# A change to a kernel

A Trainium2 kernel in raw Bass. Each change is traced through the code before it is run; then its result is given, and at the end why.

## The inputs

The reference program's inputs, by name, type and shape:

~~~text
x: float32 [16, 256, 128]
ctx_768: float32 [16, 64, 96]
mask_1x1xSxS2_bk0: bool [1, 1, 256, 64]
g_xattn: float32 [4]
g_ffn: float32 [4]
L0_xattn_Wq: float32 [128, 512]
L0_xattn_Wk: float32 [96, 512]
L0_xattn_Wv: float32 [96, 512]
L0_xattn_Wo: float32 [512, 128]
L0_xattn_bo: float32 [128]
L0_ffn_gate_w: float32 [8, 128]
L0_ffn_down_w: float32 [8, 64, 128]
L0_ffn_down_b: float32 [8, 64]
L0_ffn_up_w: float32 [8, 128, 64]
L0_ffn_up_b: float32 [8, 128]
L1_xattn_wq: float32 [128, 128]
L1_xattn_bq: float32 [128]
L1_xattn_wk: float32 [96, 128]
L1_xattn_bk: float32 [128]
L1_xattn_wv: float32 [96, 128]
L1_xattn_bv: float32 [128]
L1_xattn_wo: float32 [128, 128]
L1_xattn_bo: float32 [128]
L1_ffn_router_w: float32 [128, 8]
L1_ffn_router_b: float32 [8]
L1_ffn_we_gate: float32 [8, 128, 128]
L1_ffn_we_up: float32 [8, 128, 128]
L1_ffn_we_down: float32 [8, 128, 128]
L2_xattn_Wq: float32 [128, 1024]
L2_xattn_Wk: float32 [96, 1024]
L2_xattn_Wv: float32 [96, 1024]
L2_xattn_Wo: float32 [1024, 128]
L2_xattn_bo: float32 [128]
L2_ffn_gate_w: float32 [8, 128]
L2_ffn_gate_bias: float32 [8]
L2_ffn_w1: float32 [8, 128, 128]
L2_ffn_w3: float32 [8, 128, 128]
L2_ffn_w2: float32 [8, 128, 128]
L2_ffn_sw1: float32 [256, 128]
L2_ffn_sw3: float32 [256, 128]
L2_ffn_sw2: float32 [128, 256]
L3_xattn_ln_gamma: float32 [128]
L3_xattn_ln_beta: float32 [128]
L3_xattn_Wq: float32 [128, 1024]
L3_xattn_Wkv: float32 [96, 2048]
L3_xattn_Wo: float32 [1024, 128]
L3_xattn_bo: float32 [128]
L3_ffn_clip_x: float32 [1]
L3_ffn_clip_down: float32 [1]
L3_ffn_w_gate: float32 [352, 128]
L3_ffn_w_up: float32 [352, 128]
L3_ffn_w_down: float32 [128, 352]
~~~

## The kernel

This version passes the check below. Parts that the changes do not touch are left out, as marked.

~~~python
from collections import namedtuple
from contextlib import ExitStack
import concourse.bass as bass
from concourse import mybir
F32 = mybir.dt.float32
BF16 = mybir.dt.bfloat16
F32R = mybir.dt.float32r
U8 = mybir.dt.uint8
I32 = mybir.dt.int32
ALU = mybir.AluOpType
ACT = mybir.ActivationFunctionType
AX = mybir.AxisListType
ds = bass.ds
P = 128
BATCHES = 16
SEQ = 256
D = 128
KEYS = 64
DC = 96
TILES = BATCHES * SEQ // P
BANK = 512
# ... lines 22 to 24 left out
BN = 64
# ... lines 26 to 30 left out
class Layer:
    def __init__(self, l, H, dh, K, before):
        self.l, self.H, self.dh, self.K, self.scale = l, H, dh, K, dh ** -0.5
# ... lines 34 to 37 left out
        self.fill0 = BATCHES * sum(b.halves for b in before)
        self.small = dh < KEYS
        self.gfill0 = BATCHES * sum(b.halves for b in before if not b.small)
# ... lines 41 to 43 left out
for _l, (_heads, _dh, _rows) in enumerate([(8, 64, DC), (16, 8, DC + 1), (16, 64, DC), (16, 64, DC)]):
# ... lines 45 to 53 left out
RG = 8
SLOT = 2 * P
CAP = SPARSE * P + SLOT
SLOTS = 2 * SPARSE * P // SLOT + EXPERTS - 1
# ... lines 58 to 69 stand in the diff
assert P * FILLS * FILL_X == SORTED * ROW and P * FILLS * FILL_Y == SORTED * D
DenseStep = namedtuple("DenseStep", "k g e half opens closes a")
def dense_steps(l):
# ... lines 73 to 93 left out
class Signals:
    def __init__(self, sem):
# ... lines 96 to 100 left out
        self.attn_w_loaded = sem("attn_w_loaded")
# ... lines 102 to 106 left out
        self.consts2 = sem("consts2")
        self.half_heads_made = sem("half_heads_made")
        self.tg_made = sem("tg_made")
        self.ctxT_done = sem("ctxT_done")
        self.ctxT_evac = sem("ctxT_evac")
        self.ctx_ones = sem("ctx_ones")
        self.mn_done = sem("mn_done")
# ... lines 114 to 119 stand in the diff
        self.wq1_copied = sem("wq1_copied")
        self.q1_done = sem("q1_done")
        self.q1_evac = sem("q1_evac")
# ... lines 123 to 150 left out
        self.ctx_b_done = sem("ctx_b_done")
# ... lines 152 to 154 left out
        self.v_evac = sem("v_evac")
# ... lines 156 to 170 left out
        self.router_done = sem("router_done")
# ... lines 172 to 196 left out
        self.route_step = sem("route_step")
# ... lines 198 to 263 left out
def flamingo_program(nc, io):
    with ExitStack() as ctx:
        def sb(name, shape, dt=F32):
            return ctx.enter_context(nc.sbuf_tensor(name, shape, dt))
        def ps(name, shape, dt=F32):
            return ctx.enter_context(nc.psum_tensor(name, shape, dt))
        def sem(name):
            return ctx.enter_context(nc.semaphore(name))
        S = [ps("S0", [P, 1024]), ps("S1", [P, 1024])]
        PT = ps("PT", [P, 1024])
        GV = ps("GV", [P, BANK])
        OX = ps("OX", [P, BANK])
# ... lines 276 to 281 left out
        ctxT = sb("ctxT", [P, BATCHES * KEYS])
        arena = sb("arena", [P, 12288])
        probs = arena[:, 0:4096].rearrange("p (n c) -> p n c", n=4)
        G = arena[:, 4096:8192].rearrange("p (n c) -> p n c", n=4)
        V = arena[:, 8192:10240].rearrange("p (n c) -> p n c", n=2)
        wq_in = arena[:, 10240:11264]
        wk_in = arena[:, 11264:12032]
        ctx_in = arena[:, 8192:8192 + 8 * DC].rearrange("p (n d) -> p n d", n=8)
        wv_in = sb("wv_in", [P, 768])
        wo_in = sb("wo_in", [P, 1024])
        hid3 = arena[:, :].rearrange("p (c t) -> p c t", c=3)
        M = sb("M", [P, 16, D])
        N = sb("N", [P, 16, D])
        ctx_b = sb("ctx_b", [P, 2, KEYS])
        ident = sb("ident", [P, P])
        ident_bf = sb("ident_bf", [P, P], BF16)
        ones = sb("ones", [P, P])
# ... lines 299 to 306 left out
        bq_in = sb("bq_in", [P, 1])
        hmask = sb("hmask", [P, 16])
# ... lines 309 to 316 stand in the diff
        wq1 = M[:, 8, :]
        mask_in = sb("mask_in", [P, 2, KEYS], U8)
        mask_f = sb("mask_f", [P, 2, KEYS])
        mask_add = sb("mask_add", [P, 2, KEYS], BF16)
# ... lines 321 to 331 left out
        pT = sb("pT", [P, 2, 1024])
        wd_all = sb("wd_all", [P, EXPERTS * BN])
        qT = wd_all[:, 0:2 * P].rearrange("p (a t) -> p a t", a=2)
        wd_sel = arena[:, 2048:4096].rearrange("p (b c) -> p b c", b=BATCHES)
# ... lines 336 to 339 left out
        gwT = sb("gwT", [P, 2, 8])
        router_w = sb("router_w", [P, 8])
        router_b = sb("router_b", [P, 8])
# ... lines 343 to 364 left out
        seen = sb("seen", [P, 4, 8], BF16)
# ... lines 366 to 432 left out
        def _(sp):
            def load(dst, src, sm):
                sp.dma_start(dst, src).then_inc(sm, 16)
            def attention_weights(a):
                l = a.l
                if l:
                    sp.wait_ge(s.mn_done, a.md0)
                if l == 2:
                    sp.wait_ge(s.kT_done, 2)
                    sp.wait_ge(s.n_evac, a.mn0)
                    sp.wait_ge(s.wq1_copied, 1)
                w = a.H * a.dh
                if l == 1:
                    sp.dma_start(wq_in[:, 0:w], io["L1_xattn_wq"]).then_inc(s.attn_w_loaded, 16)
                    sp.dma_start(wk_in[0:DC, 0:w], io["L1_xattn_wk"]).then_inc(s.attn_w_loaded, 16)
                else:
                    sp.dma_start(wq_in[:, 0:w], io[f"L{l}_q_T"]).then_inc(s.attn_w_loaded, 16)
                    sp.dma_start(wk_in[:, 0:w * DC // P], io[f"L{l}_k_T"]).then_inc(s.attn_w_loaded, 16)
                    sp.dma_start(wv_in[:, 0:w * DC // P], io[f"L{l}_v_T"]).then_inc(s.attn_w_loaded, 16)
                wo = io[f"L{l}_xattn_Wo"] if l != 1 else io["L1_o_rows"]
                sp.dma_start(wo_in[:, 0:w].rearrange("p (c n) -> p c n", n=D),
# ... lines 454 to 460 stand in the diff
            load(gates_in[:, 4:8], io["g_ffn"].partition_broadcast(P), s.gates_loaded)
            load(clip_in[:, 0:1], io["L3_ffn_clip_x"].partition_broadcast(P), s.gates_loaded)
            load(clip_in[:, 1:2], io["L3_ffn_clip_down"].partition_broadcast(P), s.gates_loaded)
            load(bo_in[:, 0, :], io["L0_xattn_bo"].partition_broadcast(P), s.gates_loaded)
            for q in range(4):
                load(x[:, 8 * q:8 * q + 8, :], x_tok[:, 8 * q:8 * q + 8, :], s.x_loaded if q else s.x0_loaded)
            for l in range(1, 4):
                load(bo_in[:, l, :], io[f"L{l}_xattn_bo"].partition_broadcast(P), s.small_loaded)
            load(ln_g[:, :], io["L3_xattn_ln_gamma"].rearrange("(p a) -> p a", a=1), s.small_loaded)
            load(ln_b[:, :], io["L3_xattn_ln_beta"].rearrange("(p a) -> p a", a=1), s.small_loaded)
            load(bq_in[:, :], io["L1_xattn_bq"].rearrange("(p a) -> p a", a=1), s.small_loaded)
            load(router_b[:, :], io["L1_ffn_router_b"].partition_broadcast(P), s.small_loaded)
            load(gbias[:, :], io["L2_ffn_gate_bias"].partition_broadcast(P), s.small_loaded)
            load(gwT[:, :, :].rearrange("p a e -> p (a e)"), io["gates_T"], s.small_loaded)
            load(mask_in[:, :, :], io["mask_1x1xSxS2_bk0"].rearrange("a b (h p) k -> p (a b h) k", p=P), s.small_loaded)
            sp.wait_ge(s.consts2, 4)
            load(wd_all[:, :], io["L0_down_T"], s.f0_loaded)
            for n in range(2):
                load(wu_all[BN * n:BN * n + BN, :], io["L0_up_T"], s.f0_loaded)
# ... lines 480 to 487 left out
            zeros = q_in[:, :, :, :].rearrange("p a c d -> p (a c d)")
# ... lines 489 to 495 left out
            sp.wait_ge(s.filled, 2 * FILLS * 16)
# ... lines 497 to 510 left out
            def slots(l):
                sp.wait_ge(s.scattered1, 16 * SPARSE * l)
                sp.wait_ge(s.scattered2, 16 * SPARSE * l)
                sp.wait_ge(s.slots_step, 10 * l)
# ... lines 515 to 517 left out
                for j in range(SLOTS):
                    J = SLOTS * (l - 1) + j
                    sp.wait_ge(s.slot_y, J + 1)
                    sp.dma_start(sorted_rows(y_sorted, store_at, j), ys[:, J % Y_RING, :, :]).then_inc(s.y_stored[J % Y_RING], 16)
# ... lines 522 to 526 left out
            for g in range(GROUPS):
                n = 4 * group_at(3, g)
                sp.wait_ge(s.y_done, g + 1)
                sp.dma_start(out_tok[:, n:n + 4, :], x[:, n:n + 4, :]).then_inc(stored[g % 2], 16)
            for n in range(2):
                sp.wait_ge(stored[n], 16 * (GROUPS // 2))
        W_LOADS = [64, 144, 208, 272]
        @block.gpsimd
        def _(pool):
            pool.memset(ident[:, :], 0.0).then_inc(s.consts_made, 1)
            pool.memset(ones[:, :], 1.0).then_inc(s.consts_made, 1)
# ... lines 538 to 550 left out
            pool.wait_ge(s.consts2, 2)
            pool.tensor_copy(ident_bf[:, :], ident[:, :]).then_inc(s.consts2, 1)
            pool.affine_select(out=hmask[:, :], in_=hmask[:, :], compare_op=ALU.is_ge, fill=0.0, base=7,
                               pattern=[[8, 16]], channel_multiplier=-1).then_inc(s.consts2, 1)
            pool.wait_ge(s.consts2, 4)
            pool.tensor_tensor(half_heads[:, :], hmask[:, 0:8], hmask[:, 8:16], ALU.add).then_inc(s.half_heads_made, 1)
            def rank_constants():
                pool.memset(ones_bf[:, :], 1.0).then_inc(s.rank_consts, 1)
                pool.memset(row_d[:, :], 1.0).then_inc(s.rank_consts, 1)
                pool.memset(seen[:, :, :], 0.0).then_inc(s.rank_consts, 1)
                pool.iota(base_row[:, :, :], pattern=[[0, RG], [CAP, 8]], base=0, channel_multiplier=0,
                          allow_small_or_imprecise_dtypes=True).then_inc(s.rank_consts, 1)
# ... lines 563 to 569 left out
            def scatter(l, k, v, which=(0, 1)):
                a = ATTN[l]
                if v == 0 and 0 in which:
# ... lines 573 to 575 left out
                    pool.wait_ge(s.xn2_done, a.tile0 + RG * k + RG)
                    pool.wait_ge(s.route_step, PICK0[l] + PICK_OPS[l] * k + TAILED[l])
                    pool.wait_ge(s.pos_step, POS_OPS * (3 * (l - 1) + k + 1))
                if v == 4 and 0 in which:
                    pool.wait_ge(s.scattered1, 16 * (SPARSE * (l - 1) + RG * k + RG))
                    pool.tensor_copy(token_rows[l][:, RG * k:RG * k + RG, D:ROW], w_second[:, k, :].unsqueeze(2)).then_inc(s.second_tail, 1)
# ... lines 582 to 597 left out
            def attention(a):
                def deviations(t, r):
# ... lines 600 to 608 left out
                    if a.l != 3:
                        pool.tensor_tensor(inverse[:, r, kinds, 0], moments[:, r, kinds, 1], eps[:, :].to_broadcast(wide), ALU.add).then_inc(s.rstd_step, 1)
# ... lines 611 to 617 left out
                    pool.tensor_tensor(inverse[:, r, kinds, 1], inverse[:, r, kinds, 0], neg_half[:, :].to_broadcast(wide), ALU.pow).then_inc(s.rstd_done, 1)
                def step(t, r, i, between=None):
                    T = a.tile0 + t
                    b = 2 * i + (r + 3) // 2
                    if r % 2 == 1 and is_batch(b):
                        par = ((r + 3) // 2) % 2
                        done(pool, s.v_done, a.fill0 + a.halves * (b - 2) + a.halves - 1)
                        pool.tensor_copy(ctx_b[0:DC + 1, par, :], ctxT[0:DC + 1, ds(batch_at(a.l, b) * KEYS, KEYS)]).then_inc(s.ctx_b_done, 1)
# ... lines 626 to 681 left out
            def slots(l):
                pool.wait_ge(s.slots_step, 10 * l)
                for j in range(SLOTS):
# ... lines 685 to 689 left out
                    for n in range(2):
                        pool.tensor_copy(slot_w[:, J % 2, 2 * n:2 * n + 2, :].unsqueeze(2),
# ... lines 692 to 705 left out
            steps(pool, step)
            pool.wait_ge(s.g_done, ATTN[1].gfill0)
# ... lines 708 to 713 stand in the diff
            for b in range(0, BATCHES, 2):
                pool.load(picked, picks0[0:1, b:b + 2, :].rearrange("p b k -> p (b k)"))
# ... lines 716 to 759 left out
        def _(act):
            for q in range(2):
                act.wait_ge(s.ctxT_done, q + 1)
                act.activation(ctxT[0:DC, BANK * q:BANK * q + BANK], S[0][0:DC, BANK * q:BANK * q + BANK], ACT.Copy).then_inc(s.ctxT_evac, 1)
            def gates():
                act.wait_ge(s.gates_loaded, GATES)
                act.activation(tg[:, :], gates_in[:, :], ACT.Tanh).then_inc(s.tg_made, 1)
                act.activation(sig[:, :], clip_in[:, :], ACT.Exp, scale=-1.0).then_inc(s.sig_exp, 1)
                act.wait_ge(s.tg_made, 1)
            def prep(a, between=None):
# ... lines 770 to 772 left out
                for q in range(a.H // 8):
                    for out, banks, sm, func, scale in ((M, m_banks[q], s.m_evac, ACT.Copy, a.scale),
                                                        (N, n_banks[q], s.n_evac, ACT.Identity, tg[0:K, a.l:a.l + 1])):
                        act.wait_ge(s.m_done if out is M else s.mn_done, a.md0 + q + 1)
                        by_parity = out[0:K, 8 * q:8 * q + 8, :].rearrange("p (c e) d -> p e c d", e=2)
                        for e in range(2):
                            ins = act.activation(by_parity[:, e, :, :], banks[e][0:K, :].rearrange("p (c d) -> p c d", d=D), func, scale=scale)
                        ins.then_inc(sm, 1)
            def keys1(q):
                act.wait_ge(s.kT_done, q + 1)
# ... lines 783 to 789 stand in the diff
                k, u = (t - 12) // 8, (t - 12) % 8
                if t < 12 or k > 2:
                    return
                if (l, u) == (1, 3):
                    act.wait_ge(s.route_step, PICK0[1] + PICK_OPS[1] * k + PICKED[1])
                    act.activation(m1[:, 16:24], m2[:, 16:24], ACT.Exp).then_inc(s.route_exp, 1)
                if (l, u) == (2, 0):
# ... lines 797 to 803 stand in the diff
                    act.activation(oh1[:, 16:24, :], oh1[:, 8:16, :], ACT.Exp).then_inc(s.route_exp, 1)
            def attention(a):
                routed, rt0 = a.l in (1, 2), TILES * (a.l - 1)
                def step(t, r, i, between=None):
# ... lines 808 to 815 left out
                    if is_tile(n):
                        done(act, s.sub_done, a.tile0 + n)
                        pr = probs[:, (r + 1) % 4, 0:a.H * KEYS]
                        act.activation(pr, pr, ACT.Exp).then_inc(s.exp_done, 1)
                    n = t + 3
                    if is_tile(n):
# ... lines 822 to 826 left out
                        if a.l == 3:
                            act.activation(dst, OX[:, 0:P], ACT.Identity, scale=ln_g[:, :], bias=ln_b[:, :]).then_inc(s.xT_evac, 1)
                        else:
                            act.activation(dst, OX[:, 0:P], ACT.Copy).then_inc(s.xT_evac, 1)
                    n = t - 3
                    if is_tile(n):
                        done(act, s.xT2_done, a.tile0 + n)
                        dst = xn2T[:, (r + 1) % 2, :] if a.l == 1 and n < SPARSE else xnT[:, ds(n * P, P)]
                        act.activation(dst, OX[:, P:2 * P], ACT.Copy, accum_out=token_sum[:, ds(n, 1)] if a.l == 0 else None).then_inc(s.xT2_evac, 1)
                    if routed and is_tile(t - 4):
                        done(act, s.router_done, rt0 + t - 4)
                        act.activation(lg[:, ds(t - 4, 1), :].rearrange("p a e -> p (a e)"), OX[:, 3 * P:3 * P + 8],
                                       ACT.Copy).then_inc(s.router_evac, 1)
                    if routed and ranked(a.l, t) is not None:
# ... lines 841 to 843 left out
                        act.activation(rk.rearrange("p t e -> p (t e)"), OX[:, 3 * P + 8:3 * P + 72], ACT.Copy).then_inc(s.rank_evac, 1)
                    def filled(k):
                        if r % 2 == 1:
# ... lines 847 to 855 left out
                            act.activation(dst.rearrange("p b (h k) -> p h b k", h=4), GV[:, :].rearrange("p (h b k) -> p h b k", h=4, b=2),
                                           ACT.Copy).then_inc(s.g_evac, 1)
                            return
                        b = 2 * i + (r + 2) // 2
                        if not is_batch(b):
# ... lines 861 to 867 stand in the diff
                        act.activation(V[:, ((r + 2) // 2) % 2, BANK * k:BANK * k + BANK], GV[:, :], ACT.Copy).then_inc(s.v_evac, 1)
                    if a.halves == 2 and not a.small:
                        filled(0)
                    n = t
                    if is_tile(n):
                        for k in range(a.halves):
# ... lines 874 to 876 left out
                            act.activation(pT[:, r % 2, BANK * k:BANK * k + BANK], PT[:, BANK * k:BANK * k + BANK],
                                           ACT.Copy).then_inc(s.turned_evac, 1)
                    if a.small and is_tile(t + 3):
                        done(act, s.q1_done, t + 3)
                        done(act, s.scores_done, a.tile0 + t + 1)
                        act.activation(qT[:, (r + 3) % 2, :], (GV if t < 0 else S[(r + 1) % 2])[:, 0:P], ACT.Identity, scale=a.scale, bias=bq_scaled[:, :]).then_inc(s.q1_evac, 1)
# ... lines 883 to 885 left out
                    if a.small and is_tile(t):
                        done(act, s.attn_done, t)
                        done(act, s.out_done, a.tile0 + t - 2)
                        act.activation(attnT[:, r % 2, :], GV[:, 0:P], ACT.Copy).then_inc(s.attn_evac, 1)
# ... lines 890 to 896 left out
            act.wait_ge(s.route_step, ROUTE["exp0_ready"])
            act.activation(lg[0:16, 1, :], lg[0:16, 0, :], ACT.Exp, accum_out=r1[0:16, 0:1]).then_inc(s.f0_exp, 1)
            act.wait_ge(s.route_step, ROUTE["second0_ready"])
            act.activation(r2[0:16, 0:1], m2[0:16, 0:1], ACT.Exp).then_inc(s.f0_exp, 1)
            act.wait_ge(s.f0_gates_T, 1)
            act.activation(w0T[:, :, :].rearrange("p a b -> p (a b)"), PT[0:8, 0:3 * BATCHES], ACT.Copy).then_inc(s.f0_T_evac, 1)
            act.wait_ge(s.f0_cols, 1)
            act.activation(w0col[:, :, :].rearrange("p a b -> p (a b)"), PT[:, BANK:BANK + 2 * BATCHES], ACT.Copy).then_inc(s.f0_cols_evac, 1)
# ... lines 905 to 917 left out
            def fold_evac(a, n):
                out, sm, made, scale = ((M, s.m_evac, s.m_done, a.scale), (N, s.n_evac, s.mn_done, tg[0:DC, a.l:a.l + 1]))[n % 2]
# ... lines 920 to 926 left out
            def moe(l, step):
                def one(d):
                    done(act, s.gu_done, d.k)
                    done(act, s.hid_done, d.k - 2)
                    act.activation(silu[:, d.k % 2, :], S[0][:, BANK * (d.k % 2):BANK * (d.k % 2) + BANK], ACT.Silu).then_inc(s.silu_done, 1)
                def high(j):
# ... lines 933 to 935 left out
                    act.activation(xs_high[:, j % 2, :], turn_bank(j), ACT.Copy).then_inc(s.rows_high, 1)
# ... lines 937 to 967 left out
            for q in range(3):
                act.wait_ge(s.q_done, q + 1)
                act.activation(wq3[:, q, :, :].rearrange("p c n -> p (c n)"), S[q % 2][:, 0:384], ACT.Copy).then_inc(s.q_evac, 1)
            act.wait_ge(s.q3_rs, 1)
            act.activation(row_scale[:, :], GV[:, 0:D], ACT.Copy).then_inc(s.q_evac, 1)
            act.wait_ge(s.q3_step, Q3["x_scale"])
            def gate3(g):
                act.activation(xnT[:, ds(g * BANK, BANK)], xnT[:, ds(g * BANK, BANK)], ACT.Identity,
                               scale=sx[:, 1:2], bias=magic[:, :]).then_inc(s.x_scaled, 1)
# ... lines 977 to 983 left out
            def silu_of(g, c):
# ... lines 985 to 987 left out
                act.activation(silu3[:, c, :], src, ACT.Silu, scale=gscale[:, c:c + 1]).then_inc(s.silu3_done, 1)
# ... lines 989 to 1005 left out
            def scale_h2(g):
                hv = hid3[:, 2, g * BANK:(g + 1) * BANK]
                act.activation(hv, hv, ACT.Identity, scale=sx[:, 3:4], bias=magic[:, :]).then_inc(s.h2_scaled, 1)
            def integers_h(g):
# ... lines 1010 to 1012 left out
                act.activation(hq[:, g % 2, :, :], hid3[:, :, g * BANK:(g + 1) * BANK], ACT.Identity, bias=neg_magic[:, :]).then_inc(s.hq_made, 1)
# ... lines 1014 to 1017 left out
                    scale_h2(g + 1)
                integers_h(g)
# ... lines 1020 to 1025 stand in the diff
                    dve.wait_ge(s.add_row_made, n)
                dve.tensor_scalar(add_row[:, :], bo_in[:, a.l, :], tg[:, a.l:a.l + 1], 1.0 / a.H, ALU.mult, ALU.mult).then_inc(s.add_row_made, 1)
                dve.wait_ge(s.add_row_made, n + 1)
                row = N[DC:DC + 1, 0:a.H, :]
                bias = add_row[DC:DC + 1, :].unsqueeze(1).to_broadcast([1, a.H, D])
                dve.tensor_copy(row, bias).then_inc(s.add_row_made, 1)
            def attention(a):
                H = a.H
                W = H * KEYS
# ... lines 1035 to 1039 left out
                def step(t, r, i, between=None):
# ... lines 1041 to 1064 left out
                    if is_tile(t - 1):
# ... lines 1066 to 1073 left out
                        else:
                            dve.tensor_tensor(xt, OX[:, 2 * P:3 * P], xt, ALU.add).then_inc(s.x_done, 1)
                    if is_tile(t + 4):
                        if a.l in (2, 3) and t + 4 >= RG:
                            dve.wait_ge(s.second_added[r], 16 * (SPARSE // 4 * (a.l - 2) + (t + 4 - RG) // 4 + 1))
# ... lines 1079 to 1103 left out
                    if is_tile(n):
                        dve.wait_ge(s.max_done, T + 1)
                        done(dve, s.turned, a.half0 + a.halves * (n - 4) + a.halves - 1)
                        dve.tensor_tensor(probs[:, j, 0:W].rearrange("p (h k) -> p h k", h=H), sc,
                                          nmax[:, p, 0:H].unsqueeze(2).to_broadcast([P, H, KEYS]), ALU.add).then_inc(s.sub_done, 1)
# ... lines 1109 to 1141 left out
            v1, e1, s1 = m1[:, 8:16], m1[:, 16:24], m1[:, 24:32]
# ... lines 1143 to 1147 left out
            def after():
                dve.wait_ge(s.route_step, route_count[0])
            def mark(ins):
                route_count[0] += 1
                ins.then_inc(s.route_step, 1)
# ... lines 1153 to 1201 left out
            def count_seen(l, k):
                if k == 2:
                    done(dve, s.slots_done, 3 * (l - 1) - 1)
                after()
                mark(dve.tensor_tensor(seen[:, k + 1, :], seen[:, k, :], total8, ALU.add))
            def tails(l, k):
                return token_rows[l][:, RG * k:RG * k + RG, D:ROW].rearrange("p t a -> p (t a)")
            def position(l, k, i):
                if i == 0:
                    dve.wait_ge(s.rank_evac, 3 * (l - 1) + k + 1)
                after()
# ... lines 1213 to 1219 left out
                elif i == 3:
                    mark_pos(dve.tensor_reduce(pos_f[:, 1, :], pick_b if l == 1 else w8x, AX.X, ALU.add))
# ... lines 1222 to 1235 stand in the diff
                elif at == (1, 1):
                    top_two(4, L)
                elif at == (1, 2):
                    top_two(5, L)
                elif at == (2, 0):
                    top_two(6, L)
# ... lines 1242 to 1244 left out
                elif at == (2, 2):
                    top_two(7, L)
                elif at == (3, 0):
                    top_two(8, L)
                elif at == (3, 1):
                    top_two(9, L)
                elif at == (3, 2):
                    top_two(10, L)
# ... lines 1253 to 1281 left out
            def routing2(k, at):
                L = lg[:, RG * k:RG * k + RG, :]
                if at == (0, 0):
                    done(dve, s.route_exp, 4 + k - 1)
                    dve.wait_ge(s.router_evac, TILES + RG * k + RG)
# ... lines 1287 to 1379 left out
            dve.tensor_scalar(bq_scaled[:, :], bq_in[:, :], ATTN[1].scale, None, ALU.mult).then_inc(s.bq_made, 1)
# ... lines 1381 to 1421 left out
            dve.tensor_scalar(picks0[:, :, :].rearrange("p b k -> p k b"), GV[0:1, 0:32].rearrange("p (k b) -> p k b", k=2), -1.0, 8.0, ALU.mult, ALU.add).then_inc(s.f0_idx, 1)
# ... lines 1423 to 1426 left out
            def up_weights(b):
                if b % 2 == 0:
                    dve.load(picked, picks0[0:1, b:b + 2, :].rearrange("p b k -> p (b k)"))
                for k in range(2):
                    rows = slice(BN * k, BN * k + BN)
# ... lines 1432 to 1451 left out
            dve.wait_ge(s.x0_done, BATCHES)
# ... lines 1453 to 1491 left out
            slots_stage = [0]
            def last_routing1(product):
# ... lines 1494 to 1499 stand in the diff
                slots_before()
                dve.wait_ge(s.route_exp, 4)
                pair_weights(1, w8[:, 0, :], w8[:, 1, :])
                after()
                mark(dve.tensor_tensor(pick_a, one8, b8(w8[:, 0, :]), ALU.mult))
                after()
                mark(dve.tensor_tensor(pick_b, two8, b8(w8[:, 1, :]), ALU.mult))
                after()
                mark(dve.tensor_tensor(gate[:, :, :], pick_a, pick_b, ALU.add))
            def last_routing2():
                L = lg[:, 24:32, :]
# ... lines 1511 to 1514 left out
                after()
                mark(dve.tensor_reduce(max8, L, AX.X, ALU.max))
                after()
                mark(dve.tensor_tensor(less8, L, b8(max8), ALU.subtract))
# ... lines 1519 to 1545 left out
            def moe(l, step):
                def product(d):
# ... lines 1548 to 1550 left out
                    dve.tensor_tensor(hid[:, b, :], S[1][:, BANK * b:BANK * b + BANK], silu[:, b, :], ALU.mult).then_inc(s.hid_done, 1)
# ... lines 1552 to 1572 left out
                def slot_gated(j):
# ... lines 1574 to 1577 left out
                    dve.tensor_tensor(ys[:, J % Y_RING, :, :], PT[:, BANK * (j % 2):BANK * (j % 2) + SLOT].rearrange("p (q d) -> p q d", q=2),
                                      xs[:, J % X_RING, :, D:ROW].to_broadcast([P, 2, D]), ALU.mult).then_inc(s.slot_y, 1)
# ... lines 1580 to 1587 left out
                for n, d in enumerate(first):
# ... lines 1589 to 1595 left out
                    if d.g == 6 and d.e == BIAS_EXPERT:
                        dve.wait_ge(s.v_done, ATTN[l].fill0 + BATCHES * ATTN[l].halves)
# ... lines 1598 to 1674 left out
            def scale_y(g):
# ... lines 1676 to 1678 left out
                dve.tensor_tensor(y[:, r, :, :], PT[:, BANK * r:BANK * r + BANK].rearrange("p (t d) -> p t d", d=D),
                                  row_scale[:, :].unsqueeze(1).to_broadcast([P, 4, D]), ALU.mult).then_inc(s.y_mul, 1)
# ... lines 1681 to 1689 left out
        def _(pe):
            def mm(out, lhsT, rhs, start=True, stop=True):
                return pe.matmul(out, lhsT, rhs, start=start, stop=stop)
# ... lines 1693 to 1704 left out
            def prep(a):
                K = a.K
                pe.wait_ge(s.attn_w_loaded, W_LOADS[a.l])
# ... lines 1708 to 1723 left out
                pe.wait_ge(s.n_evac, a.mn0 + a.H // 8)
            def fold(a, n):
                q, K = n // 2, a.K
                if n == 0:
                    pe.wait_ge(s.attn_w_loaded, W_LOADS[a.l])
# ... lines 1729 to 1731 left out
                    pe.wait_ge(s.v_evac, a.fill0)
                else:
                    pe.wait_ge(s.m_evac if n % 2 else s.n_evac, a.mn0 + q + n % 2)
                for h in range(8 * q, 8 * q + 8):
                    c, rows = h // 2, slice(64 * (h % 2), 64 * (h % 2) + 64)
                    left = wv_in if n % 2 else wk_in
# ... lines 1738 to 1740 left out
            def rank(l, k):
                pe.wait_ge(s.rank_consts, 7)
                pe.wait_ge(s.route_step, PICK0[l] + PICK_OPS[l] * k + COUNTED[l])
# ... lines 1744 to 1749 left out
                mm(out, ones[0:1, :], base_row[:, :, :], start=False).then_inc(s.rank_done, 1)
            def keys1():
                K = DC + 1
                pe.wait_ge(s.attn_w_loaded, W_LOADS[1])
                for q in range(2):
                    mm(S[0][:, BANK * q:BANK * q + BANK], wk_in[0:K, 0:P], ctxT[0:K, BANK * q:BANK * q + BANK]).then_inc(s.kT_done, 1)
            def attention(a):
                H, K = a.H, a.K
                routed, rt0 = a.l in (1, 2), TILES * (a.l - 1)
                def step(t, r, i, between=None):
                    n = t + 2
                    if is_tile(n):
# ... lines 1762 to 1773 left out
                        for k in range(a.halves):
                            o = S[p][:, BANK * k:BANK * k + BANK]
                            cols = slice(BANK * k, BANK * k + BANK)
                            if a.small:
                                rows = slice(64 * k, 64 * k + 64)
# ... lines 1779 to 1803 left out
                    if routed and is_tile(t - 4):
                        pe.wait_ge(s.xT2_evac, a.tile0 + t - 3)
# ... lines 1806 to 1817 stand in the diff
                        pe.wait_ge(s.xn_done, a.tile0 + t + 4)
                        pe.transpose(OX[:, 0:P], xn[:, (r + 3) % 2, :], ident[:, :]).then_inc(s.xT_done, 1)
                    if is_tile(t - 3):
                        pe.wait_ge(s.xn2_done, a.tile0 + t - 2)
                        src = token_rows[a.l][:, t - 3, 0:D] if routed and t - 3 < SPARSE else xn2[:, (r + 1) % 2, :]
                        pe.transpose(OX[:, P:2 * P], src, ident[:, :]).then_inc(s.xT2_done, 1)
                    def output1():
                        out = GV[:, 0:P]
                        pe.wait_ge(s.attn_evac, t)
                        mm(out, ones[0:1, :], bo_in[0:1, 1, :], stop=False)
                        mm(out, attnT[:, (r + 1) % 2, :], wo1, start=False).then_inc(s.out_done, 1)
                    def values1():
# ... lines 1830 to 1839 stand in the diff
                        done(pe, s.x_done, a.tile0 + t - 1)
                        for c in range(8):
# ... lines 1842 to 1848 stand in the diff
                        if r % 2 == 1:
                            pair, kk = i + (r + 5) // 4, k + (a.halves if r == 1 else 0)
                            if a.small or not is_pair(pair):
                                return
                            if k == 0:
                                done(pe, s.v_evac, a.fill0 + a.halves * (2 * i + (r + 3) // 2) - 1)
# ... lines 1855 to 1860 left out
                            for h in range(4):
                                ins = mm(GV[:, P * h:P * h + P], M[0:K, 4 * kk + h, :], ctxT[0:K, ds(group_at(a.l, pair) * P, P)])
                            ins.then_inc(s.g_done, 1)
                        else:
# ... lines 1865 to 1868 left out
                            if k == 0:
                                pe.wait_ge(s.ctx_b_done, BATCHES * a.l + b + 1)
# ... lines 1871 to 1889 left out
                    def output():
                        vb = 2 * i + r // 2
                        pe.wait_ge(s.v_evac, a.fill0 + a.halves * vb + a.halves)
# ... lines 1893 to 1944 left out
            pe.wait_ge(s.n_evac, ATTN[2].mn0)
            keep_busy(WARM_POOLED, S[1])
            pe.wait_ge(s.route_step, ROUTE["pooled"])
            mm(OX[0:16, 0:8], pooled[:, :], gwT[:, 0, :]).then_inc(s.f0_logits, 1)
            keep_busy(WARM_PICKS, S[1])
            pe.wait_ge(s.route_step, ROUTE["picked0"])
# ... lines 1951 to 1953 left out
            pe.wait_ge(s.route_step, ROUTE["gates0"])
# ... lines 1955 to 1958 left out
            for k in range(2):
                rows = slice(BN * k, BN * k + BN)
# ... lines 1961 to 1967 left out
            def up0(b):
                pe.wait_ge(s.wd_made, b + 1)
                done(pe, s.act0_done, b - 4)
                mm(S[b // 2 % 2][:, BANK * (b % 2):BANK * (b % 2) + SEQ], wd_sel[:, b, :], xnT[:, SEQ * b:SEQ * b + SEQ]).then_inc(s.up0_done, 1)
# ... lines 1972 to 1985 left out
            for b in range(BATCHES):
                def batch():
                    if b + 3 < BATCHES:
# ... lines 1989 to 1994 left out
            pe.wait_ge(s.x0_done, BATCHES)
            slot_down = [pe.alloc_register(f"slot_down{n}") for n in range(4)]
            def moe(l, step):
                E = ffn_tiles[l]
                down_w = down_weights[l]
# ... lines 2000 to 2006 stand in the diff
                        mm(PT[0:8, BANK + 32:BANK + 64], tri[0:8, 0:8], slots_bf[:, :], stop=False)
                        ins = mm(PT[0:8, BANK + 32:BANK + 64], ident_bf[0:8, 0:8], slots_bf[:, :], start=False)
                    else:
                        pe.wait_ge(s.slots_step, 10 * (l - 1) + 5)
                        ins = mm(PT[0:1, BANK + 64:BANK + 128].rearrange("p (a n) -> p a n", a=2), ones[0:8, 0:1], slots_of[:, 1:3, :])
                    ins.then_inc(s.slots_done, 1)
                def gate_up(d):
# ... lines 2014 to 2016 left out
                    for n, sm in enumerate((s.silu_done, s.hid_done)):
                        done(pe, sm, d.k - 2)
                        cols = slice(P * (E * n + d.e), P * (E * n + d.e) + P)
                        o = S[n][:, BANK * b:BANK * b + BANK]
# ... lines 2021 to 2074 left out
                for n, d in enumerate(first):
# ... lines 2076 to 2083 left out
                    if n + 1 == len(first):
                        pe.wait_ge(s.m_evac, ATTN[l + 1].mn0 + 2)
                        pe.wait_ge(s.n_evac, ATTN[l + 1].mn0 + 2)
# ... lines 2087 to 2131 left out
            mm(GV[:, 0:D], ones[:, :], row_d[:, :]).then_inc(s.q3_rs, 1)
            pe.wait_ge(s.q_evac, 4)
            def gate_up3(g):
                done(pe, s.xq_made, g)
                rhs = xq[:, ds(g, 1), :].rearrange("p a t -> p (a t)")
                for c in range(3):
# ... lines 2138 to 2140 left out
                    mm(S[1][:, BANK * c:BANK * c + BANK] if c < 2 else PT[:, BANK:2 * BANK], wq3[:, 1, c, :], rhs).then_inc(s.gu3_done, 1)
# ... lines 2142 to 2176 left out
def kernel(**inputs):
    import numpy as np
    import concourse.bacc as bacc
    from concourse.bass_utils import run_bass_kernel_spmd
    nc = bacc.Bacc("TRN2", target_bir_lowering=False, num_devices=1)
    arrays, io = {}, {}
# ... lines 2183 to 2200 stand in the diff
        wq = np.asarray(inputs[f"L{l}_xattn_Wq"])
        if l == 3:
            wk, wv = np.split(np.asarray(inputs["L3_xattn_Wkv"]), 2, axis=1)
        else:
            wk, wv = (np.asarray(inputs[f"L{l}_xattn_{n}"]) for n in ("Wk", "Wv"))
        for n, w in (("q", wq), ("k", wk), ("v", wv)):
            laid_out[f"L{l}_{n}_T"] = by_head_pair(w)
    w1, w3, w2, sw1, sw3, sw2 = (np.asarray(inputs["L2_ffn_" + n]) for n in ("w1", "w3", "w2", "sw1", "sw3", "sw2"))
    laid_out["L2_gate_up_T"] = np.concatenate([by_expert(w1, sw1), by_expert(w3, sw3)], axis=1)
    laid_out["L2_down_T"] = np.concatenate([w2.transpose(2, 0, 1), sw2.reshape(D, 2, P).transpose(2, 1, 0)], axis=1).reshape(P, -1)
    for name in _INS:
        laid_out[name] = inputs[name]
    for name in laid_out:
        a = np.ascontiguousarray(laid_out[name])
        arrays[f"in_{name}"] = a
        io[name] = nc.dram_tensor(f"in_{name}", a.shape, mybir.dt.from_np(a.dtype), kind="ExternalInput").ap()
    io["out"] = nc.dram_tensor("out", (BATCHES, SEQ, D), F32, kind="ExternalOutput").ap()
    flamingo_program(nc, io)
    got = run_bass_kernel_spmd(nc, [arrays], core_ids=[0])
    return got.results[0]["out"]
~~~

## The check

Each version is built for the chip and then run in the instruction-level simulator with its race detector on. The run must end, and the outputs must be finite and agree with the reference within bounds. A version can fail by a data race, a semaphore race, a deadlock, NaN or inf, wrong values, a read of memory that it has not written, or a refusal by the build. The simulator fills memory that was never written with NaN and refuses most reads of bytes that still belong to an earlier tile.

## Change 1, to the kernel above

~~~diff
--- before.py
+++ after.py
@@ -58,12 +58,12 @@
 ROW = D + 1
 X_RING, Y_RING = 10, 4
 SCATTER_FROM = {1: 20, 2: 21}
-PICK_OPS, PICK0 = {1: 19, 2: 26}, {1: 20, 2: 96}
-LAST_PICK0 = {1: PICK0[1] + 3 * 19, 2: PICK0[2] + 3 * 26}
+PICK_OPS, PICK0 = {1: 20, 2: 26}, {1: 20, 2: 100}
+LAST_PICK0 = {1: PICK0[1] + 3 * 20, 2: PICK0[2] + 3 * 26}
 POS_OPS = 5
-PICKED = {1: 8, 2: 2}
-COUNTED = {1: 13, 2: 18}
-TAILED = {1: 19, 2: 26}
+PICKED = {1: 9, 2: 2}
+COUNTED = {1: 14, 2: 18}
+TAILED = {1: 20, 2: 26}
 RANK_PHASE = {1: 5, 2: 6}
 SORTED = EXPERTS * CAP + (EXPERTS - 1) * SLOT
 FILL_X, FILL_Y, FILLS = 774, 768, 37
@@ -114,6 +114,8 @@
         self.m_done = sem("m_done")
         self.m_evac = sem("m_evac")
         self.n_evac = sem("n_evac")
+        self.sides_made = sem("sides_made")
+        self.v1_zeroed = sem("v1_zeroed")
         self.attn_done = sem("attn_done")
         self.attn_evac = sem("attn_evac")
         self.kT_done = sem("kT_done")
@@ -309,8 +311,11 @@
         half_heads = sb("half_heads", [P, 8])
         bq_scaled = sb("bq_scaled", [P, 1])
         table = sb("table", [P, 1])
-        v_blocks_in = arena[0:DC + 1, 10368:10880]
-        v_blocks = N[0:DC + 1, 0:4, :].rearrange("p h d -> p (h d)").rearrange("p (e c) -> p e c", e=2)
+        wv1_in = arena[0:DC + 1, 10368:10496]
+        wv1 = N[0:DC + 1, 0, :]
+        sides = sb("sides", [P, 2])
+        v1 = N[:, 8:13, :].rearrange("p h d -> p (h d)").rearrange("p (n x) -> p n x", n=2)
+        v1_filled = v1.rearrange("p n (a x) -> p n a x", a=2)[:, :, :, 0:4 * 32].rearrange("p n a (j q) -> p n a j q", j=4)
         wo1 = N[:, 4, :]
         attnT = N[:, 5:7, :]
         kT = M[:, 0:8, :].rearrange("p h d -> p (h d)")
@@ -454,7 +459,7 @@
                              wo.rearrange("(c p) n -> p c n", p=P)).then_inc(s.attn_w_loaded, 16)
                 if l == 1:
                     sp.dma_start(wk_in[DC:DC + 1, 0:P], io["L1_xattn_bk"].rearrange("(a n) -> a n", a=1)).then_inc(s.attn_w_loaded, 16)
-                    sp.dma_start(v_blocks_in, io["L1_v_blocks"]).then_inc(s.attn_w_loaded, 16)
+                    sp.dma_start(wv1_in, io["L1_v_rows"]).then_inc(s.attn_w_loaded, 16)
             sp.dma_start(ctx_in[:, :, :], io["ctx_768"].rearrange("b k d -> (b k) d").rearrange("(n p) d -> p n d", p=P)).then_inc(s.ctx_loaded, 16)
             attention_weights(ATTN[0])
             load(gates_in[:, 0:4], io["g_xattn"].partition_broadcast(P), s.gates_loaded)
@@ -708,6 +713,7 @@
             pool.wait_ge(s.attn_w_loaded, W_LOADS[1])
             pool.tensor_copy(wq1, wq_in[:, 0:P]).then_inc(s.wq1_copied, 1)
             pool.wait_ge(s.out_done, TILES)
+            pool.memset(v1, 0.0).then_inc(s.v1_zeroed, 1)
             pool.wait_ge(s.f0_loaded, F0)
             pool.wait_ge(s.f0_idx, 1)
             picked = [pool.alloc_register(f"down_pick{n}") for n in range(4)]
@@ -783,7 +789,7 @@
                 act.activation(kT[:, BANK * q:BANK * q + BANK], S[0][:, BANK * q:BANK * q + BANK], ACT.Copy).then_inc(s.m_evac, 1)
             def values1():
                 act.wait_ge(s.attn_w_loaded, W_LOADS[1])
-                act.activation(N[0:DC + 1, 0:4, :].rearrange("p h d -> p (h d)"), v_blocks_in, ACT.Copy).then_inc(s.n_evac, 1)
+                act.activation(wv1, wv1_in, ACT.Copy).then_inc(s.n_evac, 1)
             def output1():
                 act.activation(wo1, wo_in[:, 0:D], ACT.Copy).then_inc(s.n_evac, 1)
             def route_exponential(l, t):
@@ -797,7 +803,7 @@
                     act.wait_ge(s.route_step, PICK0[2] + PICK_OPS[2] * k + PICKED[2])
                     act.activation(oh1[:, 16:24, :], oh1[:, 8:16, :], ACT.Exp).then_inc(s.route_exp, 1)
             def last_route_exponential(l):
-                act.wait_ge(s.route_step, LAST_PICK0[l] + (12 if l == 1 else 2))
+                act.wait_ge(s.route_step, LAST_PICK0[l] + (13 if l == 1 else 2))
                 if l == 1:
                     act.activation(m1[:, 16:24], m2[:, 16:24], ACT.Exp).then_inc(s.route_exp, 1)
                 else:
@@ -861,7 +867,13 @@
                             return
                         done(act, s.v_done, a.fill0 + a.halves * b + (1 if a.small else k))
                         if a.small:
-                            act.activation(V[:, ((r + 2) // 2) % 2, 0:2 * P], S[(r + 1) % 2][:, BANK:BANK + 2 * P], ACT.Copy).then_inc(s.v_evac, 2)
+                            if b == 0:
+                                act.wait_ge(s.sides_made, 4)
+                                act.wait_ge(s.v1_zeroed, 1)
+                            for e in range(2):
+                                act.activation(v1_filled[:, b % 2, :, :, 8 * e:8 * e + 8],
+                                               S[(r + 1) % 2][:, BANK:BANK + P].rearrange("p (a j e d) -> p e a j d", a=2, j=4, e=2)[:, e, :, :, :],
+                                               ACT.Identity, scale=sides[:, e:e + 1]).then_inc(s.v_evac, 1)
                             return
                         if k == 0:
                             done(act, s.out_done, a.tile0 + 2 * b - 3)
@@ -1020,6 +1032,9 @@
         @block.vector
         def _(dve):
             dve.memset(ctxT[DC:P, :], 1.0).then_inc(s.ctx_ones, 1)
+            for e in range(2):
+                dve.memset(sides[0:64, e:e + 1], 1.0 - e).then_inc(s.sides_made, 1)
+                dve.memset(sides[64:P, e:e + 1], 1.0 * e).then_inc(s.sides_made, 1)
             def prep(a):
                 n = 2 * max(a.l - 1, 0)
                 if n:
@@ -1222,14 +1237,19 @@
                 else:
                     mark_pos(dve.tensor_copy(pos[l][:, :, RG * k:RG * k + RG], pos_f))
             w8x = oh2[:, 16:24, :]
+            def add_router_bias(L):
+                after()
+                mark(dve.tensor_tensor(L, L, router_b[:, :].unsqueeze(1).to_broadcast([P, RG, 8]), ALU.add))
             def routing1(k, at):
                 L = lg[:, RG * k:RG * k + RG, :]
                 if at == (0, 0):
                     dve.wait_ge(s.router_evac, RG * k + RG)
+                    add_router_bias(L)
+                elif at == (0, 1):
                     top_two(0, L)
-                elif at == (0, 1):
+                elif at == (0, 2):
                     top_two(1, L)
-                elif at == (0, 2):
+                elif at == (0, 3):
                     top_two(2, L)
                 elif at == (1, 0):
                     top_two(3, L)
@@ -1494,6 +1514,7 @@
                 L = lg[:, 24:32, :]
                 dve.wait_ge(s.router_evac, TILES)
                 dve.wait_ge(s.route_exp, 3)
+                add_router_bias(L)
                 for i in range(11):
                     top_two(i, L)
                 gap()
@@ -1806,12 +1827,7 @@
                         if a.l == 1:
                             pe.wait_ge(s.f1_loaded, 64)
                         left = xn2T[:, r % 2, :] if a.l == 1 and t - 4 < SPARSE else xnT[:, (t - 4) * P:(t - 3) * P]
-                        if a.l == 1:
-                            mm(OX[:, 3 * P:3 * P + 8], left, router_w[:, :], stop=False)
-                            ins = mm(OX[:, 3 * P:3 * P + 8], ones[0:1, :], router_b[0:1, :], start=False)
-                        else:
-                            ins = mm(OX[:, 3 * P:3 * P + 8], left, gwT[:, 1, :])
-                        ins.then_inc(s.router_done, 1)
+                        mm(OX[:, 3 * P:3 * P + 8], left, router_w[:, :] if a.l == 1 else gwT[:, 1, :]).then_inc(s.router_done, 1)
                     if routed and ranked(a.l, t) is not None:
                         rank(a.l, ranked(a.l, t))
                     if is_tile(t + 3):
@@ -1830,10 +1846,9 @@
                         b = 2 * i + (r + 2) // 2
                         if r % 2 == 1 or not is_batch(b):
                             return
-                        pe.wait_ge(s.ctx_b_done, BATCHES + b + 1)
                         done(pe, s.v_evac, a.fill0 + 2 * b - 1)
                         for e in range(2):
-                            ins = mm(S[(r + 1) % 2][64 * e:64 * e + 64, BANK:BANK + 2 * P], ctx_b[0:DC + 1, ((r + 2) // 2) % 2, :], v_blocks[:, e, :])
+                            ins = mm(S[(r + 1) % 2][64 * e:64 * e + 64, BANK:BANK + P], ctxT[0:DC + 1, b * KEYS:b * KEYS + KEYS], wv1)
                         ins.then_inc(s.v_done, 2)
                     def heads1():
                         pe.wait_ge(s.v_evac, a.fill0 + 2 * (2 * i + r // 2) + 2)
@@ -1842,7 +1857,8 @@
                             if c % 4 == 0:
                                 done(pe, s.turned_evac, a.half0 + 2 * t + c // 4)
                             rows = slice(32 * (c % 4), 32 * (c % 4) + 32)
-                            ins = mm(GV[rows, 0:P], V[:, (r // 2) % 2, 32 * c:32 * c + 32], pT[:, r % 2, P * c:P * c + P],
+                            at = 32 * (c % 4) + 144 * (c // 4)
+                            ins = mm(GV[rows, 0:P], v1[:, (r // 2) % 2, at:at + 32], pT[:, r % 2, P * c:P * c + P],
                                      start=c < 4, stop=c >= 4)
                         ins.then_inc(s.attn_done, 1)
                     def fill(k):
@@ -2000,7 +2016,7 @@
                 slots0 = SLOTS * (l - 1)
                 def count_slots(stage):
                     if stage == 0:
-                        pe.wait_ge(s.route_step, PICK0[l] + PICK_OPS[l] * 2 + (15 if l == 1 else 20))
+                        pe.wait_ge(s.route_step, PICK0[l] + PICK_OPS[l] * 2 + (16 if l == 1 else 20))
                         ins = mm(PT[0:8, BANK:BANK + 32], seen[:, 3, :], ones_bf[:, 0:32])
                     elif stage == 1:
                         pe.wait_ge(s.slots_step, 10 * (l - 1) + 3)
@@ -2183,18 +2199,12 @@
     laid_out = {
         "gates_T": np.concatenate([np.asarray(inputs["L0_ffn_gate_w"]).T, np.asarray(inputs["L2_ffn_gate_w"]).T], axis=1),
         "L1_o_rows": np.asarray(inputs["L1_xattn_wo"]).reshape(2, 4, 16, D).transpose(1, 0, 2, 3).reshape(P, D),
-        "L1_v_blocks": np.zeros((DC + 1, 2, 8, 32), np.float32),
+        "L1_v_rows": np.concatenate([np.asarray(inputs["L1_xattn_wv"]), np.asarray(inputs["L1_xattn_bv"])[None, :]], axis=0),
         "L0_down_T": np.asarray(inputs["L0_ffn_down_w"]).transpose(2, 0, 1).reshape(D, EXPERTS * BN),
         "L0_up_T": np.asarray(inputs["L0_ffn_up_w"]).transpose(2, 0, 1).reshape(BN, EXPERTS * D),
     }
     def by_head_pair(w):
         return w.T.reshape(-1, P, w.shape[0]).transpose(1, 0, 2).reshape(P, -1)
-    wv1 = np.concatenate([np.asarray(inputs["L1_xattn_wv"]), np.asarray(inputs["L1_xattn_bv"])[None, :]], axis=0).reshape(DC + 1, 8, 2, 8)
-    for e in range(2):
-        for c in range(8):
-            at = 16 * (c // 4) + 8 * e
-            laid_out["L1_v_blocks"][:, e, c, at:at + 8] = wv1[:, c, e, :]
-    laid_out["L1_v_blocks"] = laid_out["L1_v_blocks"].reshape(DC + 1, 512)
     def by_expert(w, shared):
         return np.concatenate([w.transpose(2, 0, 1), shared.reshape(2, P, D).transpose(2, 0, 1)], axis=1).reshape(D, -1)
     for l in (0, 2, 3):
~~~

### Trace

1. The diff, hunk by hunk.
- Constants: `PICK_OPS[1]` goes 19→20, `PICK0[2]` 96→100, `PICKED[1]` 8→9, `COUNTED[1]` 13→14, `TAILED[1]` 19→20, and `LAST_PICK0` follows.
- `Signals`: adds `sides_made` and `v1_zeroed`.
- SBUF: `v_blocks` becomes `wv1` (`N[0:97, 0]`). `sides` [128, 2] is new. `v1` is `N[:, 8:13]`, with `v1_filled` as a view of it.
- SP: loads `L1_v_rows`. Pool: memset of `v1`.
- ACT: copies `wv1`, waits 13 instead of 12, and evacuates values with two masked activations.
- DVE: four memsets of `sides`, plus `add_router_bias` in `routing1` and `last_routing1`.
- PE: the router is one matmul. `values1` reads `ctxT` and drops its `ctx_b_done` wait. `heads1` reads `v1`. `count_slots` waits 16 instead of 15.
- Host: `L1_v_rows` replaces the block layout.

2. Route counters. `add_router_bias` marks once per group: three groups in `routing1` and one in `last_routing1`. Layer 1 therefore has 4·20 = 80 marks from 20, ending at 100, which is the new `PICK0[2]`. Before, 20 + 4·19 = 96. The in-loop exponential waited for 8 marks and now waits for 9, since the bias comes first. The last group runs bias, `top_two` 0..10 and `gap()`, which is 1+11+1 = 13 and matches the ACT wait. `count_slots` waits PICK0[1]+40+16, one more inside group 2. The layer 0 `ROUTE` marks precede 20 and do not move. The numbers agree.

3. Is `(0, 3)` a slot that DVE really visits? `top_two(2, L)` moved there. The printed branches show second coordinates 0, 1 and 2, and the call site is left out. If the slot is never called, a mark is lost and the fixed `route_step` counts that PE and ACT wait for are off. Layer 2 places 26 marks in the same eight-tile period, more than 3·8 = 24, which fits a fourth slot without proving it. This stays a residual risk.

4. Does the bias add race with its neighbours? In the loop it follows `dve.wait_ge(s.router_evac, RG * k + RG)`, and in the last group `router_evac` at TILES. ACT evacuates only later tiles, at other columns of `lg`. The add starts with `after()`. `top_two(0, L)` now reads bytes that DVE has just written, and the Trainium skill's VectorE page says the DRAIN does not make such a read safe. A wait inside `top_two` is needed, and its body is left out. Every printed sibling operation calls `after()` before `mark`, which makes the wait likely but leaves it unproved.

5. Is `router_b` on all partitions and loaded? SP loads it with `partition_broadcast(P)` on `small_loaded`. DVE reads `bq_in` from the same semaphore before layer 1. The exact wait value is unprinted, but no partial count orders any one of several DMAs in flight together on one semaphore. The operand `unsqueeze(1).to_broadcast([P, RG, 8])` matches `L`, [128, 8, 8].

6. Router matmul. With default start and stop it writes `OX[:, 384:392]`. The earlier pair also began with `start=True`, so the bits cleared are the same. Layer 2 still reads `gwT[:, 1, :]`. `router_done` still gets one increment per tile.

7. The host array. `wv` [96,128] with `bv` as row 96 gives [97,128]. The destination `arena[0:97, 10368:10496]` has the same shape and lies beyond the 128 columns of `wq_in` used in layer 1. The DMAs number five, so 64+80 = 144 still matches `W_LOADS[1]`.

8. The layout of `v1`. 5·128 = 640 columns, n=2 gives 320 each, and a=2 gives 160 each, of which 128 are j=4 by q=32. Value (a,j,e) goes to 160a+32j+8e. `heads1` reads 32 columns from 32j+144a.
- c=0: 0..31, with data at 0..15 and zeros at 16..31.
- c=4: 144..175, where 144..159 is the untouched gap and data sits at 160..175, offsets 16..31.
- c=7: 240..271, where 240..255 are q 16..31 of j=2 and data begins at 256. This stays below 320.
The removed host code placed values at 16(c//4)+8e, the same offsets.

9. Head order and mask. PSUM columns split as `(a j e d)`, so head = 8a+2j+e = 2c+e, as `reshape(DC + 1, 8, 2, 8)` had it. PE writes all heads to rows 0..63 and 64..127. `sides[:, 0]` is 1 on the lower half and 0 on the upper, and `sides[:, 1]` is the reverse. The wrong half becomes 0 times a finite value. Each output AP is [128,2,4,8], as is the input, within four dimensions. Identity with a [P,1] scale is legal on ScalarE.

10. Who writes the zeros, and when? Pool's `memset(v1)` follows `out_done` at TILES. Layer 0 has H=8 and uses `N[:, 0:8]` only. ACT at b=0 waits `v1_zeroed` 1 and `sides_made` 4, and the four DVE memsets supply that 4. PE reads after `v_evac`, so the order carries over. Before the memset Pool needs layer 0 results and the layer 1 weight loads, which SP issues behind layer 0's `mn_done`, so no cycle appears. Another alias of N columns 8..12 in left-out lines cannot be excluded.

11. Reuse of a `v1` half. ACT writes batch t//2+1 at even t after its `v_done`. PE read the previous tenant, batch t//2−1, by step t−1, and matmuls complete in program order. Buffers `b % 2` and `(r // 2) % 2` agree. At the end, layer 2's `fold_evac` writes N heads 0..7, including `attnT`, before heads 8..15, so whatever protects `attnT` also covers `v1`.

12. Counting `v_evac`. One increment of 2 becomes two of 1. `heads1` waits fill0+2b+2 and `values1` waits through `done` on 2b−1, that is 2b: even values, hence both activations. A left-out wait at an odd value would now pass half way, though none is printed.

13. The removed wait. Pool copied `ctxT[... batch_at(a.l, b)...]`, while PE now uses b directly. `batch_at` is left out. Layers 2 and 3 begin with tiles that need no `second_added`, which suggests a rotated order there. Layer 1 follows layer 0 and its `q1`, `attn_done` and `xnT` indices are plain t, so identity fits. `keys1` already reads `ctxT[0:97]` on PE earlier, so the ones row and the evacuations are ordered.

14. Pool still fills `ctx_b` in layer 1 and increments `ctx_b_done`, so layer 2's `BATCHES * a.l + b + 1` still holds. Those fills have no reader now. Repeated writes of `ctx_b` are ordered by Pool's own wait on `rstd_step`, whose increment comes from a Pool instruction issued after the copy.

15. Names. DVE's local `v1 = m1[:, 8:16]` shadows only inside the vector function. Pool, ACT and PE see the outer `v1` as far as printed.

16. Weighing. The arithmetic of counters, layout and masks agrees throughout. The remaining doubts rest on unseen lines, among them slot `(0, 3)`, the wait in `top_two`, odd `v_evac` waits and `batch_at(1, b)`. The riskiest new access is PE's read of the zero gap in `v1`, closed by `act.wait_ge(s.v1_zeroed, 1)` ahead of `v_evac`. The forecast is that the version passes.

Verdict before the run: it passes the check (chance of passing: 77 in 100).

### Result

The version passed the check.

## Why change 1 passed

A near version failed with a data race:

~~~text
RaceCondition: Serialization hazard (Pool instruction with Q7 core 4 writing SBUF partitions 64-79 then Pool instruction with Q7 core 0 writing SBUF partitions 64-79): the earlier instruction is Pool instruction #19 and engine Pool is only synchronized with Pool instructions through #18 when the current instruction issues; two Q7 cores both reading, or both writing, the same 16 SBUF partitions at the same time can corrupt data and hang the Pool engine (seen on trn2 hardware). Make the Pool engine wait for the earlier instruction's completion before it issues the current one.
Earlier instruction:
[cut]
~~~

From that version to this one:

~~~diff
--- before.py
+++ after.py
@@ -560,7 +560,4 @@
             pool.wait_ge(s.consts2, 4)
             pool.tensor_tensor(half_heads[:, :], hmask[:, 0:8], hmask[:, 8:16], ALU.add).then_inc(s.half_heads_made, 1)
-            for e in range(2):
-                pool.memset(sides[0:64, e:e + 1], 1.0 - e).then_inc(s.sides_made, 1)
-                pool.memset(sides[64:P, e:e + 1], 1.0 * e).then_inc(s.sides_made, 1)
             def rank_constants():
                 pool.memset(ones_bf[:, :], 1.0).then_inc(s.rank_consts, 1)
@@ -1036,4 +1033,7 @@
         def _(dve):
             dve.memset(ctxT[DC:P, :], 1.0).then_inc(s.ctx_ones, 1)
+            for e in range(2):
+                dve.memset(sides[0:64, e:e + 1], 1.0 - e).then_inc(s.sides_made, 1)
+                dve.memset(sides[64:P, e:e + 1], 1.0 * e).then_inc(s.sides_made, 1)
             def prep(a):
                 n = 2 * max(a.l - 1, 0)
~~~

The easiest place to break was the making of `sides`. Its halves start at partitions 0 and 64, and ACT scales the values with them. This version writes them on VectorE with `dve.memset(sides[64:P, e:e + 1], 1.0 * e)`, and ACT waits for `s.sides_made` at 4 before its first use.

The near version ran the same four memsets on Pool, right after `half_heads`, with no wait between. The message names core 4 and then core 0 writing partitions 64-79, with Pool synchronized only through #18. Its rule decides the case: two Q7 cores must not write the same 16 partitions unordered. Pool counts its cores from the operand's start partition. A write that starts at 0 and covers 64-79 therefore gives them to core 4, and `sides[64:P, ...]` gives them to core 0. The earlier instruction is likely the `half_heads` add, since its text is cut. Different columns do not help.

VectorE has no Q7 cores and runs all partitions in lockstep, so the moved memsets cannot form that pair. The Pool instruction that this change adds, `pool.memset(v1, 0.0)`, starts at partition 0, as the printed `wq1` copy before it does, so each core keeps its own partitions.

On a chip. No chip run of this version is shown, and a pass in the simulator leaves that open.

The trace in hindsight. The forecast was right. Steps 2, 8, 9 and 10 carried it: 4·20 marks from 20 give 100, the gap columns 128..159 are zeroed, each `sides` column clears the opposite half, and four DVE memsets meet the wait for 4. Step 10 counted those memsets but never asked which engine may write at a start of 64 with no wait after a write that starts at 0 and reaches past partition 63, which is the near version's fault. Steps 3, 4, 12 and 13 rested on left-out lines or a guess: slot `(0, 3)`, the wait in `top_two`, odd `v_evac` waits and `batch_at(1, b)`. The pass settles these four for the check only.

To carry over. When small constants are written in partition halves, check the engine: on Pool, cores count from the operand's start partition, so a start-64 write after an unwaited start-0 write that reaches past partition 63 puts two cores on the same partitions.
